# A change to a kernel

A Trainium2 kernel in raw Bass. Each change is traced through the code before it is run; then its result is given, and at the end why.

## The inputs

From the reference program:

~~~python
kernel_name = 'mk_seq_preln_d1_jaxref_r4_9b5737'
~~~

The reference program's inputs, by name, type and shape:

~~~text
L0_attn_x: float32 [8, 1024, 256]
L0_attn_mem: float32 [64, 256]
L0_attn_wq: float32 [256, 256]
L0_attn_wk: float32 [256, 256]
L0_attn_wv: float32 [256, 256]
L0_attn_wo: float32 [256, 256]
L0_attn_w1: float32 [1024, 256]
L0_attn_b1: float32 [1024]
L0_attn_w2: float32 [256, 1024]
L0_attn_b2: float32 [256]
L0_attn_lin1: float32 [256, 256]
L0_attn_lin2: float32 [256, 256]
L0_attn_alpha: float32 []
L0_attn_theta: float32 []
L0_ffn_gate_w: float32 [8, 256]
L0_ffn_gate_b: float32 [8]
L0_ffn_W1: float32 [8, 256, 1024]
L0_ffn_b1: float32 [8, 1024]
L0_ffn_W2: float32 [8, 1024, 256]
L0_ffn_b2: float32 [8, 256]
~~~

## The kernel

This version passes the check below. Parts that the changes do not touch are left out, as marked.

~~~python
import numpy as np
import concourse.bass as bass
from concourse import mybir
from concourse.alu_op_type import AluOpType as ALU
from contextlib import ExitStack
F32 = mybir.dt.float32
F32R = mybir.dt.float32r
BF16 = mybir.dt.bfloat16
I32 = mybir.dt.int32
U16 = mybir.dt.uint16
ACTF = mybir.ActivationFunctionType
AX = mybir.AxisListType
P = 128
B, S, D = 8, 1024, 256
HID = 1024
# ... lines 16 to 19 left out
GRP = 4
NGRP = NBLK // GRP
NPAIR = NBLK // 2
KC = D // P
HC = HID // P
# ... lines 25 to 29 left out
ROW = D + 4
# ... lines 31 to 35 left out
NCH = len(SIZES)
NZ = 3
OUTSIDE = 65536.0
SB = CAP // P
# ... lines 40 to 59 left out
    def at(self, *key):
        n = self.count.get(key if len(key) > 1 else key[0], 0)
        return self.sem, self.base + n * self.step if n else 0
# ... lines 63 to 69 left out
    def wait_ge(self, sem, value):
        if value > self.seen.get(sem.num, 0):
            self.engine.wait_ge(sem, value)
            self.seen[sem.num] = value
# ... lines 74 to 80 left out
class Shared:
    def __init__(self, sb):
        self.x = [sb(f"shared_x{i}", [P, GRP * D]) for i in range(2)]
        self.xT = [sb(f"shared_xT{i}", [P, KC * GRP * P]) for i in range(2)]
        self.w1 = sb("w1_h", [P, KC, HID], F32R), sb("w1_l", [P, KC, HID], F32R)
        self.keys = [sb(f"keys_{k}", [P, KC * 9 * P], F32R) for k in ("h", "l")]
        self.oT = sb("shared_oT", [P, KC * GRP * P])
    def w2T(self):
        return [t[:, 0:HC * D].rearrange("p (k d) -> p k d", d=D) for t in self.keys]
# ... lines 90 to 154 left out
def attention_phase(nc, io, sems, shared, next_xT, next_b1, oT_out):
    with ExitStack() as ctx:
# ... lines 157 to 161 left out
        def signal(name, events, step=1):
            made.append(Signal(sems, name, events, step))
            return made[-1]
# ... lines 165 to 169 left out
        neg_half = sb("neg_half", [P, GRP])
# ... lines 171 to 175 left out
        w1h, w1l = shared.w1
        xT = [t[:].rearrange("p (k t) -> p k t", k=KC) for t in shared.xT]
        xTh = [w1h[:, i].rearrange("p (k t) -> p k t", k=KC) for i in range(2)]
        xTl = [w1l[:, i].rearrange("p (k t) -> p k t", k=KC) for i in range(2)]
# ... lines 180 to 349 left out
        def scalar(e):
# ... lines 351 to 401 left out
            def round_w1(n):
                k, cols = n // 2, slice((n % 2) * (HID // 2), (n % 2 + 1) * (HID // 2))
                act.wait_ge(*w1_in[k].at(0))
                act.wait_ge(*final_use(NGRP - 2 + k))
                e.activation(w1h[:, k, cols], shared.x[k][:, cols], ACTF.Copy).then_inc(*w1_high(n))
# ... lines 407 to 436 left out
        def vector(e):
# ... lines 438 to 455 left out
            def norm_apply(G, part):
                s, src = G % 2, x_g[G % 2]
                dve.wait_ge(*rstd_made.at(G))
                dve.wait_ge(*xn_out[s].at(before(G), min(1, blocks(before(G)) - 1)))
                dve.wait_ge(*tx_done.at(before(G), min(1, blocks(before(G)) - 1)))
                for j in range(2 * part, 2 * part + 2):
                    i = e.tensor_scalar(xn[s][:, j], src[:, j], mv[s][:, j, 0:1], rstd[s][:, 1, j:j + 1],
                                        ALU.subtract, ALU.mult)
                if part:
                    i.then_inc(*xn_made(G))
# ... lines 466 to 517 left out
            both(norm_apply, 0)
# ... lines 519 to 524 left out
            for u in opening()[3:]:
                if u[0] == "stats":
                    both(norm_stats, u[1])
                elif u[0] == "apply":
                    both(norm_apply, u[1])
                else:
                    do[u[0]](*u[1:])
            for a in TURNS:
# ... lines 533 to 547 left out
                elif 0 <= a and G < NGRP and j < 3:
                    norm_apply(G, j - 1)
                if a in w2T_turns:
                    rest_w2T(w2T_turns.index(a))
        def gpsimd(e):
            pool = Engine(e)
            def root(G):
# ... lines 555 to 558 left out
                e.tensor_tensor(rstd[s][:, 1], rstd[s][:, 0], neg_half[:], ALU.pow).then_inc(*rstd_made(G))
# ... lines 560 to 576 left out
            def rest_w1(n):
                k, cols = n // 2, slice((n % 2) * (HID // 2), (n % 2 + 1) * (HID // 2))
                pool.wait_ge(*w1_high.at(n))
                e.tensor_tensor(w1l[:, k, cols], shared.x[k][:, cols], w1h[:, k, cols], ALU.subtract)
            e.memset(neg_half[:], -0.5).then_inc(*half_set(0))
# ... lines 582 to 676 left out
class Routed:
    def __init__(self, sb, sems):
# ... lines 679 to 681 left out
        self.w2 = sb("r_w2_h", [P, HC, D], F32R), sb("r_w2_l", [P, HC, D], F32R)
# ... lines 683 to 688 left out
    def scatter(self, e, io, k, C):
        for j in range(SIZES[C]):
            e.indirect_dma_start(
                io["xbuf_d"][k], bass.IndirectOffsetOnAxis(ap=self.slot[C % 2][:, k, j:j + 1], axis=0), self.rows[C % 3][:, j], None,
                bounds_check=NSLOT - 1, oob_is_err=False).then_inc(*self.out[k][C % 3](C, j))
# ... lines 694 to 700 left out
def gradient_banks():
    z = [("z", g, i) for g in range(TILES) for i in range(2)]
    out = [("hT", g, i) for g in range(2) for i in range(2)] + [("pred", 0), ("dT", 0)]
    for p in range(1, PAIRS):
# ... lines 705 to 712 left out
        g1 = [("g1", p - 1, t) for t in range(4)]
        out += g1 + [("pred", p)] if p < NPAIR else [("pred", p)] + g1[:2] + [("dT", p)] + g1[2:]
    out += [("dh", TILES - 1, i) for i in range(2)] + [(k, NPAIR, t) for k in ("g2", "g1") for t in range(4)]
# ... lines 716 to 733 left out
def gradient_phase(nc, io, sems, shared, halves, g1, g2, b1n, b2n, first_xT, b1_in, oT_out, chunk_in):
    with ExitStack() as ctx:
# ... lines 736 to 740 left out
        def signal(name, events, step=1):
            made.append(Signal(sems, name, events, step))
            return made[-1]
        hf = [sb(f"h_full{i}", [P, HID]) for i in range(2)]
        rest = [sb("silu_rest", [P, HID]), shared.oT]
        sp = shared.x + [sb(f"silu_slope{i}", [P, HID]) for i in (2, 3)]
        w1h, w1l = shared.w1
        w2Th, w2Tl = shared.w2T()
        w2h, w2l = sb("w2_h", [P, KC, HID], F32R), sb("w2_l", [P, KC, HID], F32R)
# ... lines 750 to 754 left out
        dz_sum = sb("dz_sum", [P, HID])
        db2 = sb("db2_parts", [P, KC, PAIRS])
        rates, b1c = sb("g_rates_sb", [P, 4]), sb("b1_col", [P, HC])
# ... lines 758 to 763 left out
        hh = [sb(f"h_h{i}", [P, HID], F32R) for i in range(2)]
        hl = [sb(f"h_l{i}", [P, HID], F32R) for i in range(2)]
        hT_f = [sb(f"hT_full{i}", [P, HID]) for i in range(2)]
        wordsT = [sb(f"h_wordsT{i}", [P, 2 * HC, P], U16) for i in range(2)]
        hTh, hTl = (t[:].rearrange("p (k t) -> p k t", k=HC) for t in halves)
        dzh = [sb(f"dz_h{i}", [P, HID], F32R) for i in range(2)]
        dzl = [sb(f"dz_l{i}", [P, HID], F32R) for i in range(2)]
# ... lines 771 to 776 left out
        kinds = {k: [u[1:] if len(u) > 2 else u[1] for u in z_use + other_use if u[0] == k]
                 for k in ("z", "hT", "pred", "dT", "dh", "g2", "g1")}
# ... lines 779 to 788 left out
        z_done, hT_done, pred_done, dT_done, dh_done, g2_done, g1_done = (
            signal(k + "_done", kinds[k]) for k in ("z", "hT", "pred", "dT", "dh", "g2", "g1"))
# ... lines 791 to 802 left out
        g2_added, g1_added = signal("g2_added", kinds["g2"]), signal("g1_added", kinds["g1"])
# ... lines 804 to 815 left out
        zeroed = signal("zeroed", ("g1", "dz", "g2"))
# ... lines 817 to 821 left out
        def freed(*u):
# ... lines 823 to 829 left out
            return {"hT": hT_low, "pred": dp_made, "dT": dp_low, "dh": dz_half,
                    "g2": g2_added, "g1": g1_added}[kind].at(*key)
# ... lines 832 to 837 left out
        old = [(g1[:, k], w1_v[:, k]) for k in range(2)]
        old += [(g2[:, 4 * k:4 * k + 4], w2T_v[:, 4 * k:4 * k + 4]) for k in range(2)]
        old_sb = [t[:] if n < 2 else t[:].rearrange("p (a b) -> p a b", b=D) for n, t in enumerate([sp[1], rest[1], hf[1], rest[0]])]
        def tensor(e):
            pe = Engine(e)
            def forward(p, b):
                g = 2 * p + b
                for i, hc in enumerate(cols):
                    pe.wait_ge(*seeded.at(g, i))
                    pe.wait_ge(*xT_low.at(p))
                    matmul_split(e, bank("z", g, i)[:], [(xTh[:, k, block[b]], xTl[:, k, block[b]]) for k in range(KC)],
                                 [(w1h[:, k, hc], w1l[:, k, hc]) for k in range(KC)], onto=True).then_inc(*z_done(g, i))
# ... lines 850 to 898 left out
            def accumulate_w1(p, t):
# ... lines 900 to 902 left out
                pe.wait_ge(*freed("g1", p, t))
                matmul_split(e, bank("g1", p, t)[:], [(xnh[s][:, b, k * P:(k + 1) * P], xnl[s][:, b, k * P:(k + 1) * P]) for b in range(n)],
                             [(dzh[b][:, hc], dzl[b][:, hc]) for b in range(n)]).then_inc(*g1_done(p, t))
            for i in range(ZBANKS):
                e.matmul(banks[i][:], w1h[:, 0, 0:P], w1h[:, 0, 0:512], start=True, stop=True).then_inc(*bits_set(i))
# ... lines 908 to 952 left out
            for k in range(HC):
                i = e.matmul(sums[:, k:k + 1], dz_sum[:, k * P:(k + 1) * P], rates[:, 0:1], start=True, stop=True)
            i.then_inc(*sums_done(0))
        def scalar(e):
# ... lines 957 to 973 left out
            def forward(p, b):
                g = 2 * p + b
                for i, hc in enumerate(cols):
# ... lines 977 to 980 left out
                    e.activation(sp[g % 4][:, hc], bank("z", g, i)[:], ACTF.Sigmoid).then_inc(*sig_half(g, i))
# ... lines 982 to 1102 left out
            for t in range(4):
                act.wait_ge(*g1_added.at(PAIRS - 1, t))
                e.activation(w1h[:, t // 2, cols[t % 2]], g1[:, t // 2, cols[t % 2]], ACTF.Copy).then_inc(*new_high(t))
        def vector(e):
# ... lines 1107 to 1185 left out
            def add_w1(p, t):
                dst = g1[:, t // 2, cols[t % 2]]
# ... lines 1188 to 1190 left out
                e.tensor_tensor(dst, bank("g1", p, t)[:], dst, ALU.add).then_inc(*g1_added(p, t))
# ... lines 1192 to 1202 left out
            def final_w1(t):
                dst = g1[:, t // 2, cols[t % 2]]
                dve.wait_ge(*g1_done.at(NPAIR, t))
                dve.wait_ge(*folded.at(t // 2))
                e.scalar_tensor_tensor(dst, bank("g1", NPAIR, t)[:], rates[:, 3:4], dst, ALU.mult, ALU.add).then_inc(*g1_added(NPAIR, t))
# ... lines 1208 to 1296 left out
            e.scalar_tensor_tensor(b1n[:], bank("sums")[:, 0:HC], rates[:, 3:4], b1c[:], ALU.mult, ALU.add)
            for t in range(4):
                k, hc = t // 2, cols[t % 2]
                dve.wait_ge(*new_high.at(t))
                e.tensor_tensor(w1l[:, k, hc], g1[:, k, hc], w1h[:, k, hc], ALU.subtract)
        def gpsimd(e):
# ... lines 1303 to 1326 left out
            e.memset(g1[:], 0.0).then_inc(*zeroed("g1"))
# ... lines 1328 to 1360 left out
        def sync(e):
# ... lines 1362 to 1391 left out
            sp_.wait_ge(*zeroed.at("g1"))
            sp_.wait_ge(*oT_in[1].at(1))
            for n in range(SLOTS // P // CLEAR):
                e.dma_start(xbuf_rows[n // parts_n][:, n % parts_n * width:(n % parts_n + 1) * width],
                            g1[:].rearrange("p a b -> p (a b)").bitcast(U16)[:, 0:width]).then_inc(*rows_out(n))
# ... lines 1397 to 1431 left out
    for C in range(NCH):
# ... lines 1433 to 1435 left out
def merge_phase(nc, io, sems, shared, routed, halves, g1, g2, b1n, b2n, chunk_in, first_w1, first_w2):
    with ExitStack() as ctx:
# ... lines 1438 to 1442 left out
        def signal(name, events, step=1, new=False):
            made.append(Signal(sems, name, events, step, new))
            return made[-1]
        w1h, w1l = shared.w1
        w2h, w2l = routed.w2
# ... lines 1448 to 1450 left out
        ident, before_f = routed.ident, sb("m_before_f", [P, P])
        earlier, ones = sb("m_before", [P, P], BF16), sb("m_ones", [P, P], BF16)
        experts = sb("expert_ids", [P, E])
        neg_half = sb("m_neg_half", [P, GRP])
# ... lines 1455 to 1462 left out
        hh, hl = sb("m_hh", [P, HC, T], F32R), sb("m_hl", [P, HC, T], F32R)
# ... lines 1464 to 1467 left out
        rows = routed.rows
# ... lines 1469 to 1474 left out
        spare = sb("m_spare", [P, 1])
# ... lines 1476 to 1481 left out
        sidx = routed.slot
# ... lines 1483 to 1493 left out
        hidden_of = [(C, t) for C in chunks for t in range(HC)]
# ... lines 1495 to 1528 left out
        e_w1_high = signal("m_e_w1_high", range(KC))
        exp_made = signal("m_exp_made", chunks)
        x1_made, x2_split = (signal(f"m_{n}", tails) for n in ("x1_made", "x2_split"))
        const_set = signal("m_const_set", range(6))
        h_low = signal("m_h_low", [(C, t) for C, t in hidden_of if t < HC - 1])
# ... lines 1534 to 1536 left out
        def freed(*u):
            n = turn[u] - 2
            if n < 0:
                return const_set.sem, 0
# ... lines 1541 to 1544 left out
        def earlier_hidden(C, t, n):
            i = HC * C + t - n
            return hidden_of[i] if i >= 0 else (-1, 0)
        def low_made(C, t):
            return h_low_last.at(C) if t == HC - 1 else h_low.at(C, t)
        def tensor(e):
            pe = Engine(e)
            def hidden(C, t):
# ... lines 1553 to 1555 left out
                matmul_split(e, ps_z[(HC * C + t) % NZ][:, 0:N], [(w1h[:, k, mc], w1l[:, k, mc]) for k in range(KC)],
# ... lines 1557 to 1575 left out
            def gate2_part(C, n):
# ... lines 1577 to 1579 left out
                pe.wait_ge(*h_made.at(C, HC - 1))
# ... lines 1581 to 1605 left out
            def sum_gate():
                pe.wait_ge(*gate_in.at(0))
                pe.wait_ge(*const_set.at(4))
# ... lines 1609 to 1611 left out
            def router(C, n):
                blocks = parts_of(C)[n]
                pe.wait_ge(*merged.at(C, n))
                pe.wait_ge(*gate_centred.at(0))
                pe.wait_ge(*lg_scaled.at(C - 1))
                if C == NCH - 1:
                    pe.wait_ge(*placed.at(C - 1, 1))
                for j in range(blocks.start, blocks.stop):
                    for k in range(KC):
                        i = e.matmul(ps_l[:, j * E:(j + 1) * E], ga[:, k, j * P:(j + 1) * P], gate_c[:, k], start=k == 0, stop=k == KC - 1)
                i.then_inc(*logits_done(C, n))
            def dispatch(C):
                pe.wait_ge(*chosen.at(C, 2))
                pe.wait_ge(*earlier_made.at(0))
                pe.wait_ge(*const_set.at(5))
                pe.wait_ge(*lg_scaled.at(C))
                n = SIZES[C]
                out = ps_c[:, 0:(n + 1) * n_hot].rearrange("p (j x) -> p j x", x=n_hot)
                ones_of = hot[:].rearrange("p j k x -> p j (k x)")
                e.matmul(out, earlier[:], ones_of[:, 0:n + 1], start=True, stop=False)
                for i in range(n):
                    x = e.matmul(out[:, i + 1:], ones[:], ones_of[:, i:i + 1].broadcast_to([P, n - i, n_hot]), start=False, stop=i == n - 1)
                x.then_inc(*counts_done(C))
            for C in chunks:
                tail, sent = C >= 1, C >= 2
                hidden(C, 0)
                hidden(C, 1)
                if tail:
                    gate2(C - 1)
                for t in (2, 3, 4, 5):
                    hidden(C, t)
                if tail:
                    residual(C - 1, 0)
                    router(C - 1, 0)
                hidden(C, 6)
                hidden(C, 7)
                gate1(C)
                if C == 0:
                    sum_gate()
                if sent:
                    dispatch(C - 2)
                memory_out(C, 0, 0)
                memory_out(C, 0, 1)
                memory_out(C, 1, 0)
                memory_out(C, 1, 1)
# ... lines 1657 to 1671 stand in the diff
            act = Engine(e)
            def hidden(C, t):
                r = (HC * C + t) % NZ
                act.wait_ge(*z_done.at(C, t))
                e.activation(sig[r][:, 0:SIZES[C] * P], ps_z[r][:, 0:SIZES[C] * P], ACTF.Sigmoid, bias=b1n[:, t:t + 1]).then_inc(*sig_made(C, t))
            def round_hidden(C, t):
                act.wait_ge(*h_made.at(C, t))
                act.wait_ge(*om_done.at(C - 1, 1))
                e.activation(hh[:, t, 0:SIZES[C] * P], hf[(HC * C + t) % NZ][:, 0:SIZES[C] * P], ACTF.Copy).then_inc(*h_high(C, t))
            def gate1(C, m):
                act.wait_ge(*merged_T.at(*final_part(C - 1)))
                act.wait_ge(*logits_done.at(*final_part(C - 1)))
                act.wait_ge(*gate1_done.at(C, m))
                e.activation(ga[:, m, 0:SIZES[C] * P], bank("gate1", C, m)[:, 0:SIZES[C] * P], ACTF.Sigmoid).then_inc(*gate1_made(C, m))
            def gate2_part(C, n):
                acc = part_bank(n)[:].rearrange("p (m t) -> p m t", m=KC)
                act.wait_ge(*merged.at(*final_part(C - 1)))
                act.wait_ge(*gate2_done.at(C, n))
                e.activation(gb[:, :, columns(parts_of(C)[n])], acc, ACTF.Sigmoid).then_inc(*gate2_made(C, n))
            def gate2(C):
                act.wait_ge(*merged.at(*final_part(C - 1)))
                for m in range(KC):
                    act.wait_ge(*gate2_done.at(C, m))
                    e.activation(gb[:, m, 0:SIZES[C] * P], bank("gate2", C, m)[:, 0:SIZES[C] * P], ACTF.Sigmoid).then_inc(*gate2_made(C, m))
# ... lines 1696 to 1704 left out
            def round_xT(C):
                act.wait_ge(*chunk_in[C % 2].at(C, final_pair(C)))
                act.wait_ge(*z_done.at(C - 1, HC - 1))
# ... lines 1708 to 1719 left out
                s, blocks = C % 2, parts_of(C)[n]
                act.wait_ge(*merged_T.at(C, n))
                act.wait_ge(*x1_out[s].at(C - 2))
                if C < NCH - 1:
                    act.wait_ge(*x2_made.at(*final_part(C - 2)))
                else:
                    act.wait_ge(*x2_made.at(C, n))
                e.activation(x1[s][:, blocks], ps_r[:, blocks], ACTF.Copy).then_inc(*x1_made(C, n))
            def split_x2(C, n):
                blocks = parts_of(C)[n]
                act.wait_ge(*x2_made.at(C, n))
                for k in range(TOPK):
                    act.wait_ge(*routed.landed(k, C - 3))
                e.activation(rows[C % 3][:, blocks, 0:2 * D].rearrange("p j (s n) -> p j s n", s=2),
                             x2[:, blocks].bitcast(U16).rearrange("p j (n s) -> p j s n", s=2), ACTF.Copy).then_inc(*x2_split(C, n))
            def exponent(C):
# ... lines 1736 to 1741 stand in the diff
                hidden(C, 1)
                round_hidden(C, 0)
                if tail:
                    gate2(C - 1)
                hidden(C, 2)
                round_hidden(C, 1)
                for t in (3, 4, 5):
                    hidden(C, t)
                    round_hidden(C, t - 1)
                    if (C, t) == (0, 3):
                        round_oT(0)
                    if (C, t) == (0, 4):
                        round_lin(0)
                    if (C, t) == (0, 5):
                        round_w2(0)
                hidden(C, 6)
                round_hidden(C, 5)
                if C == 0:
                    round_w2(1)
                hidden(C, 7)
                round_hidden(C, 6)
                gate1(C, 0)
                round_hidden(C, 7)
                if tail:
                    copy_x1(C - 1, 0)
                gate1(C, 1)
                if C == 0:
# ... lines 1769 to 1774 stand in the diff
                        act.wait_ge(*first_w1.at(0))
                        act.wait_ge(*z_done.at(NCH - 1, HC - 1))
                        e.activation(w1h[:, k], g1[:, k], ACTF.Copy).then_inc(*e_w1_high(k))
                if C + 1 < NCH:
# ... lines 1779 to 1789 stand in the diff
                r = slice(4 * k, 4 * k + 4)
                act.wait_ge(*first_w2.at(0))
                act.wait_ge(*om_done.at(NCH - 1, 1))
                e.activation(w2h[:, r], g2[:, r], ACTF.Copy)
            split_x2(NCH - 1, 0)
            exponent(NCH - 1)
            split_x2(NCH - 1, 1)
            for n in range(2):
                copy_x1(NCH - 1, n)
        def vector(e):
            dve = Engine(e)
            def hidden(C, t):
                r = (HC * C + t) % NZ
                dve.wait_ge(*sig_made.at(C, t))
                dve.wait_ge(*low_made(*earlier_hidden(C, t, NZ)))
                N = SIZES[C] * P
                e.scalar_tensor_tensor(hf[r][:, 0:N], ps_z[r][:, 0:N], b1n[:, t:t + 1], sig[r][:, 0:N], ALU.add, ALU.mult).then_inc(*h_made(C, t))
            def rest_hidden(C, t):
                dve.wait_ge(*h_high.at(C, t))
                N = SIZES[C] * P
                e.tensor_tensor(hl[:, t, 0:N], hf[(HC * C + t) % NZ][:, 0:N], hh[:, t, 0:N], ALU.subtract).then_inc(*h_low_last(C))
# ... lines 1811 to 1878 left out
            def norm_apply(C, n):
                y, blocks = sums(C), parts_of(C)[n]
                dve.wait_ge(*rstd_made.at(C, n))
                dve.wait_ge(*x2_split.at(*final_part(C - 1)))
                for j in range(blocks.start, blocks.stop):
                    i = e.tensor_scalar(x2[:, j], y[:, j], mv[:, j, 0:1], rstd[:, 1, j:j + 1], ALU.subtract, ALU.mult)
                i.then_inc(*x2_made(C, n))
                for k in range(TOPK):
                    dve.wait_ge(*routed.landed(k, C - 3))
                dve.wait_ge(*tokens_in.at(0))
                dve.wait_ge(*const_set.at(3))
                e.tensor_copy(routed.tails(C)[:, blocks, 0], tokens[:, C * GRP + blocks.start:C * GRP + blocks.stop]).then_inc(*numbered(C, n))
            def router(C):
                n, wide = SIZES[C], [P, SIZES[C], E]
                src = ps_l.rearrange("p (j x) -> p j x", x=E)
                dve.wait_ge(*logits_done.at(*final_part(C)))
                dve.wait_ge(*gate_b_in.at(0))
                dve.wait_ge(*chosen.at(C - 1, 0))
                dve.wait_ge(*shifted.at(C - 1, 0))
                dve.wait_ge(*rstd_made.at(*final_part(C)))
                e.tensor_tensor(lg[:, 0:n], src[:, 0:n], rstd[:, 1, 0:n].unsqueeze(2).broadcast_to(wide), ALU.mult).then_inc(*lg_scaled(C))
                dve.wait_ge(*lg_scaled.at(C))
                e.tensor_tensor(lg[:, 0:n], lg[:, 0:n], gate_b[:].unsqueeze(1).broadcast_to(wide), ALU.add).then_inc(*lg_made(C))
                dve.wait_ge(*lg_made.at(C))
                dve.wait_ge(*shifted.at(C - 1, 1))
                for j in range(n):
                    i = e.max(top[:, j], lg[:, j])
                i.then_inc(*lg_top(C))
            def shift(C):
                n, best = SIZES[C], top[:, 0:SIZES[C], 0:1]
                dve.wait_ge(*lg_top.at(C))
                dve.wait_ge(*exp_made.at(C - 1))
                e.tensor_tensor(below[:, 0:n, 0:E], lg[:, 0:n], best.broadcast_to([P, n, E]), ALU.subtract).then_inc(*shifted(C, 0))
                e.tensor_tensor(below[:, 0:n, E:], top[:, 0:n, 0:TOPK], best.broadcast_to([P, n, TOPK]), ALU.subtract).then_inc(*shifted(C, 1))
            def weigh(C):
                n = SIZES[C]
                dve.wait_ge(*exp_made.at(C))
                e.tensor_reduce(sm[:, 0, 0:n], pr[:, 0:n, 0:E], AX.X, ALU.add).then_inc(*weighed(C, 0))
                dve.wait_ge(*weighed.at(C, 0))
                e.reciprocal(sm[:, 1, 0:n], sm[:, 0, 0:n]).then_inc(*weighed(C, 1))
                dve.wait_ge(*weighed.at(C, 1))
                dve.wait_ge(*placed.at(C - 1, 7))
                e.tensor_tensor(top_p[:, 0:n], pr[:, 0:n, E:], sm[:, 1, 0:n].unsqueeze(2).broadcast_to([P, n, TOPK]),
                                ALU.mult).then_inc(*weighed(C, 2))
            def choose_experts(C):
                n, wide = SIZES[C], [P, SIZES[C], E]
                dve.wait_ge(*lg_top.at(C))
                for j in range(n):
                    i = e.max_index(idx[:, j], top[:, j], lg[:, j])
                i.then_inc(*chosen(C, 0))
                dve.wait_ge(*chosen.at(C, 0))
                dve.wait_ge(*placed.at(C - 1, 5))
                e.tensor_copy(idf[:, :, 0:n], idx[:, 0:n, 0:TOPK].rearrange("p j k -> p k j")).then_inc(*chosen(C, 1))
                dve.wait_ge(*chosen.at(C, 1))
                dve.wait_ge(*experts_in.at(0))
                dve.wait_ge(*counts_done.at(C - 1))
                dve.wait_ge(*placed.at(C - 1, 2))
                for k in range(TOPK):
                    i = e.tensor_tensor(hot[:, 0:n, k], experts[:].unsqueeze(1).broadcast_to(wide),
                                        idf[:, k, 0:n].unsqueeze(2).broadcast_to(wide), ALU.is_equal)
                i.then_inc(*chosen(C, 2))
            def dispatch(C):
                n, wide = SIZES[C], [P, SIZES[C], E]
                dve.wait_ge(*counts_done.at(C))
                dve.wait_ge(*const_set.at(2))
                dve.wait_ge(*placed.at(C - 1, 7))
                for k in range(TOPK):
                    src = ps_c[:, 0:n * n_hot].rearrange("p (j k x) -> p j k x", k=TOPK, x=E)[:, :, k]
                    i = e.tensor_tensor(pos_e[:, k, 0:n], src, counts[:, k].unsqueeze(1).broadcast_to(wide), ALU.add)
                i.then_inc(*placed(C, 0))
                dve.wait_ge(*placed.at(C, 0))
                e.tensor_tensor(counts[:], counts[:], ps_c[:, n * n_hot:(n + 1) * n_hot].rearrange("p (k x) -> p k x", x=E),
                                ALU.add).then_inc(*placed(C, 1))
                e.tensor_tensor(pos_e[:, :, 0:n], pos_e[:, :, 0:n], hot[:, 0:n].rearrange("p j k x -> p k j x"), ALU.mult).then_inc(*placed(C, 2))
                dve.wait_ge(*placed.at(C, 2))
                e.tensor_reduce(pos[:, :, 0:n], pos_e[:, :, 0:n], AX.X, ALU.add).then_inc(*placed(C, 3))
                dve.wait_ge(*placed.at(C, 3))
                e.tensor_scalar(keep[:, :, 0:n], pos[:, :, 0:n], float(CAP), None, ALU.is_lt).then_inc(*placed(C, 4))
                e.scalar_tensor_tensor(slots[:, :, 0:n], idf[:, :, 0:n], float(CAP), pos[:, :, 0:n], ALU.mult, ALU.add).then_inc(*placed(C, 5))
                dve.wait_ge(*placed.at(C, 4))
                e.tensor_scalar(slots2[:, :, 0:n], keep[:, :, 0:n], -OUTSIDE, OUTSIDE, ALU.mult, ALU.add).then_inc(*placed(C, 6))
                dve.wait_ge(*placed.at(C, 6))
                for k in range(TOPK):
                    dve.wait_ge(*routed.landed(k, C - 2))
                e.tensor_tensor(sidx[C % 2][:, :, 0:n], slots[:, :, 0:n], slots2[:, :, 0:n], ALU.add)
                dve.wait_ge(*const_set.at(3))
                dve.wait_ge(*weighed.at(C, 2))
                e.tensor_tensor(routed.tails(C)[:, 0:n, 1:1 + TOPK], top_p[:, 0:n],
                                keep[:, :, 0:n].rearrange("p k j -> p j k"), ALU.mult).then_inc(*placed(C, 7))
            for C in chunks:
                tail, sent = C >= 1, C >= 2
                hidden(C, 0)
                hidden(C, 1)
                if tail:
                    second_term(C - 1, 0)
                hidden(C, 2)
                if tail:
                    merge(C - 1, 0)
                for t in (3, 4, 5):
                    hidden(C, t)
                    if sent and t == 3:
                        weigh(C - 2)
                    if sent and t == 4:
                        choose_experts(C - 2)
                    if (C, t) == (0, 3):
                        rest_oT(0)
                    if (C, t) == (0, 4):
                        rest_lin(0)
                    if (C, t) == (0, 5):
                        rest_w2(0)
                hidden(C, 6)
                if C == 0:
                    rest_w2(1)
                hidden(C, 7)
                rest_hidden(C, 7)
                if sent:
                    dispatch(C - 2)
                if C == 0:
                    rest_lin(1)
                    dve.wait_ge(*before_in.at(0))
                    e.tensor_copy(earlier[:], before_f[:]).then_inc(*earlier_made(0))
# ... lines 2000 to 2023 stand in the diff
                merge(NCH - 1, n)
            for n in range(2):
                norm_stats(NCH - 1, n)
            norm_apply(NCH - 1, 0)
            router(NCH - 1)
            choose_experts(NCH - 1)
            shift(NCH - 1)
# ... lines 2031 to 2036 stand in the diff
                pool.wait_ge(*h_high.at(C, t))
                N = SIZES[C] * P
                e.tensor_tensor(hl[:, t, 0:N], hf[(HC * C + t) % NZ][:, 0:N], hh[:, t, 0:N], ALU.subtract).then_inc(*h_low(C, t))
            def root(C, n):
                blocks = parts_of(C)[n]
                pool.wait_ge(*var_made.at(C, n))
                pool.wait_ge(*const_set.at(1))
                e.tensor_tensor(rstd[:, 1, blocks], rstd[:, 0, blocks], neg_half[:, blocks], ALU.pow).then_inc(*rstd_made(C, n))
            def scatter(C, k):
                pool.wait_ge(*placed.at(C, 7))
                pool.wait_ge(*numbered.at(*final_part(C)))
                pool.wait_ge(*x2_split.at(*final_part(C)))
                routed.scatter(e, io, k, C)
            e.memset(ones[:], 1.0).then_inc(*const_set(0))
            e.memset(neg_half[:], -0.5).then_inc(*const_set(1))
            e.memset(counts[:], 0.0).then_inc(*const_set(2))
            for C in range(3):
                i = e.memset(routed.tails(C), 0.0)
            i.then_inc(*const_set(3))
            e.memset(ones_f[:], 1.0).then_inc(*const_set(4))
            e.memset(hot[:, GRP], 0.0).then_inc(*const_set(5))
            for C in chunks:
                for t in range(HC - 1):
                    rest_hidden(C, t)
                if C >= 1:
                    root(C - 1, 0)
                if C >= 2:
                    for k in range(TOPK):
                        scatter(C - 2, k)
            for n in range(2):
                root(NCH - 1, n)
            scatter(NCH - 2, 0)
            scatter(NCH - 1, 0)
        def sync(e):
            sp = Engine(e)
            def load_oT(C):
                sp.wait_ge(*merged.at(*final_part(C - 2)))
                for h, pair in chunk_pairs(C):
                    e.dma_start(oT[C % 2][:, :, 2 * h * P:(2 * h + 2) * P], io["oT_d"][pair]).then_inc(*oT_in[C % 2](C, h))
            def load_x(C):
                sp.wait_ge(*x_added.at(C - 2))
                e.dma_start(x_t[C % 2], io["xT"][C]).then_inc(*x_in[C % 2](C))
            def store_x1(C):
                sp.wait_ge(*x1_made.at(*final_part(C)))
                e.dma_start(x1_v[:, chunk_blocks(C)], x1[C % 2][:, 0:SIZES[C]]).then_inc(*x1_out[C % 2](C))
            load_oT(0)
            load_x(0)
            e.dma_start(gate[:], io["gateT"].rearrange("(c p) n -> p c n", p=P)).then_inc(*gate_in(0))
            e.dma_start(gate_b[:], io["gate_b"]).then_inc(*gate_b_in(0))
            e.dma_start(ident[:], io["ident"]).then_inc(*ident_in(0))
            e.dma_start(before_f[:], io["before"]).then_inc(*before_in(0))
            e.dma_start(experts[:], io["experts"]).then_inc(*experts_in(0))
# ... lines 2089 to 2091 left out
            for C in chunks:
# ... lines 2093 to 2098 left out
                if C == 0:
                    e.dma_start(g1[:], io["W1"][0].rearrange("(c p) n -> p c n", p=P)).then_inc(*first_w1(0))
# ... lines 2101 to 2116 left out
def expert_phase(nc, io, sems, shared, routed, s1, s2, w1_in, w2_in):
    with ExitStack() as ctx:
# ... lines 2119 to 2123 left out
        def signal(name, events, step=1, new=False):
            made.append(Signal(sems, name, events, step, new))
            return made[-1]
        ident, b1 = routed.ident, sb("e_b1", [P, E, HC])
        b2 = sb("e_b2", [P, E, D])
        w1h, w1l = shared.w1
        w2h, w2l = routed.w2
        tail = [sb(f"slot_tail{i}", [P, SB, ROW - D]) for i in range(2)]
# ... lines 2132 to 2137 left out
        hh, hl = sb("e_hh", [P, HC, CAP], F32R), sb("e_hl", [P, HC, CAP], F32R)
# ... lines 2139 to 2148 left out
        groups = [others if i else first for i in range(ROUNDS)]
        rounds = range(ROUNDS)
        ups = [(i, t) for i in rounds for t in range(HC)]
        halves_of = [(i, k) for i in rounds for k in range(2)]
        groups_of = [(i, n) for i in rounds for n in range(len(groups[i]))]
        rows_of = [(i, b) for i in rounds for b in range(SB)]
        b1_in, b2_in = (signal(f"e_{n}_in", [0], 16) for n in ("b1", "b2"))
        slots_in = [signal(f"slots_in{i}", [(r, b) for r in range(i or 2, ROUNDS, 2) for b in range(SB)], 16) for i in range(2)]
        first_in = [signal(f"first_slots_in{b}", [0], 16) for b in range(SB)]
        tail_in = [signal(f"slot_tail_in{i}", range(i, ROUNDS, 2), 16) for i in range(2)]
        rows_in, rows_out = (signal(n, rows_of, 16, new=True) for n in ("token_rows_in", "token_rows_out"))
        first_T, up_done, y_done = signal("e_first_T", range(len(groups[0]))), signal("up_done", ups), signal("e_y_done", rows_of)
        rows_made = signal("e_rows_made", rows_of)
        empty_made, token_made, prob_made = (signal(n, rounds) for n in ("empty_made", "token_made", "prob_made"))
        w1_low, w2_low = signal("e_w1_low", halves_of[2:]), signal("e_w2_low", halves_of)
        xT_low, h_high, h_low = signal("e_xT_low", groups_of), signal("e_h_high", ups), signal("e_h_low", ups)
        y_made = signal("y_made", rows_of)
        w1_high, w2_high = signal("e_w1_high", halves_of[2:]), signal("e_w2_high", halves_of[2:])
        joined, xT_high, h_full = signal("e_joined", groups_of[len(groups[0]):]), signal("e_xT_high", groups_of), signal("e_h_full", ups)
        cleared = signal("e_cleared", [0])
        by_act, by_dve = (0, 2, 4), (1, 3)
        act_joined, dve_joined = signal("e_act_joined", by_act), signal("e_dve_joined", by_dve)
        def before(i, t, n):
            return ups[HC * i + t - n] if HC * i + t >= n else (-1, 0)
        def final_group(i):
            return i, len(groups[i]) - 1
        def slots_of(i, n):
            bs = groups[i][n]
            return slice(bs[0] * P, (bs[-1] + 1) * P)
        def first_bank(n):
            return ps_x[:, 2 * D * n:] if n < 2 else ps_y[0]
        def first_view(n):
            bs = groups[0][n]
            src = first_bank(n)[:, 0:KC * len(bs) * P].rearrange("p (a m t) -> p m a t", m=KC, t=P)
            return slice(bs[0], bs[-1] + 1), src
        def turn(i, b):
            return ps_y[(SB * i + b) % 2][:, 0:D]
        def tensor(e):
            pe = Engine(e)
            def transpose_first(n):
                bs, out = groups[0][n], first_bank(n)
                for a, b in enumerate(bs):
                    pe.wait_ge(*(act_joined.at(b) if b in by_act else dve_joined.at(b)))
                    for m in range(KC):
                        x = e.transpose(out[:, (a * KC + m) * P:(a * KC + m + 1) * P], first_rows[:, b, m * P:(m + 1) * P], ident[:])
                x.then_inc(*first_T(n))
            def up(i, t):
                mc, out = slice(t * P, (t + 1) * P), ps_z[t % 2]
                pe.wait_ge(*w1_low.at(i, KC - 1))
                pe.wait_ge(*h_full.at(*before(i, t, 2)))
                for s in range(2):
                    pe.wait_ge(*xT_low.at(*((0, 1) if (i, s) == (0, 0) else final_group(i))))
                    cols = slice(s * HALF, (s + 1) * HALF)
                    x = matmul_split(e, out[:, s, 0:HALF], [(w1h[:, k, mc], w1l[:, k, mc]) for k in range(KC)],
                                     [(xh[:, k, cols], xl[:, k, cols]) for k in range(KC)])
                x.then_inc(*up_done(i, t))
            def down(i, b, half):
                rows_b, ks, out = slice(b * P, (b + 1) * P), range(4 * half, 4 * half + 4), turn(i, b)
                if half == 0:
                    n = SB * i + b - 2
                    pe.wait_ge(*y_made.at(n // SB, n % SB))
                pe.wait_ge(*h_low.at(i, ks[-1]))
                pe.wait_ge(*w2_low.at(i, half))
                x = matmul_split(e, out, [(hh[:, k, rows_b], hl[:, k, rows_b]) for k in ks],
                                 [(w2h[:, k], w2l[:, k]) for k in ks], half == 0, half == 1)
                if half:
                    x.then_inc(*y_done(i, b))
            for _ in range(8):
                e.matmul(ps_z[0][:, 0], w1h[:, 0, 0:P], w1h[:, 0, 0:512], start=True, stop=True)
            for n in range(len(groups[0])):
                transpose_first(n)
            for i in rounds:
                for t in range(HC):
# ... lines 2222 to 2229 left out
        def scalar(e):
            act = Engine(e)
            def round_w1(i):
                for k in range(KC):
                    act.wait_ge(*w1_in.at(i))
                    act.wait_ge(*up_done.at(i - 1, HC - 1))
                    e.activation(w1h[:, k], s1[:, k], ACTF.Copy).then_inc(*w1_high(i, k))
# ... lines 2237 to 2241 left out
            def round_slots(i, n):
# ... lines 2243 to 2250 left out
                act.wait_ge(*up_done.at(i - 1, HC - 1))
# ... lines 2252 to 2260 left out
            def up(i, t):
# ... lines 2262 to 2264 left out
                e.activation(hf[(HC * i + t) % NHF][:].rearrange("p (s n) -> p s n", s=2), ps_z[t % 2][:, :, 0:HALF],
# ... lines 2266 to 2272 left out
            for i in rounds:
                for t in range(HC):
# ... lines 2275 to 2281 left out
        def vector(e):
            dve = Engine(e)
            def rest_w1(i):
                for k in range(KC):
                    dve.wait_ge(*w1_high.at(i, k))
                    e.tensor_tensor(w1l[:, k], s1[:, k], w1h[:, k], ALU.subtract).then_inc(*w1_low(i, k))
# ... lines 2288 to 2292 left out
            def slot_tokens(i):
                x = tail[i % 2]
# ... lines 2295 to 2315 left out
            def up(i, t):
                h = hf[(HC * i + t) % NHF]
                dve.wait_ge(*h_full.at(i, t))
                dve.wait_ge(*y_done.at(i - 1, SB - 1))
                e.tensor_copy(hh[:, t], h[:]).then_inc(*h_high(i, t))
                dve.wait_ge(*h_high.at(i, t))
                e.tensor_tensor(hl[:, t], h[:], hh[:, t], ALU.subtract).then_inc(*h_low(i, t))
            def add_bias(i, b):
                dve.wait_ge(*rows_in.at(i, SB - 1))
                dve.wait_ge(*prob_made.at(i))
                dve.wait_ge(*b2_in.at(0))
                e.scalar_tensor_tensor(rows[:, b], b2[:, i % E], prob[i % 2][:, b:b + 1], rows[:, b],
                                       ALU.mult, ALU.add).then_inc(*rows_made(i, b))
            def weigh(i, b):
                dve.wait_ge(*y_done.at(i, b))
                dve.wait_ge(*rows_made.at(i, b))
                dve.wait_ge(*rows_out.at(i - 1, SB - 1))
                e.scalar_tensor_tensor(ys[:, b], turn(i, b), prob[i % 2][:, b:b + 1], rows[:, b], ALU.mult, ALU.add).then_inc(*y_made(i, b))
            for b in by_dve:
                join_first(b)
            for n in range(len(groups[0])):
                rest_first(n)
            slot_tokens(0)
            for k in range(2):
                rest_w2(0, k)
            for i in rounds:
                for t in range(HC):
                    up(i, t)
                    if i and t in (1, 3):
                        rest_w2(i, t // 2)
                if i + 1 < ROUNDS:
                    rest_w1(i + 1)
                add_bias(i, 0)
                weigh(i, 0)
                add_bias(i, 1)
                weigh(i, 1)
                if i + 1 < ROUNDS:
                    rest_slots(i + 1, 0)
                for b in range(2, SB):
                    add_bias(i, b)
                if i + 1 < ROUNDS:
                    slot_tokens(i + 1)
                weigh(i, 2)
                weigh(i, 3)
                if i + 1 < ROUNDS:
                    rest_slots(i + 1, 1)
                weigh(i, 4)
        def gpsimd(e):
# ... lines 2364 to 2373 left out
            def scatter(i):
                for b in range(SB):
                    pool.wait_ge(*y_made.at(i, b))
                    e.indirect_dma_start(
                        io["out"], bass.IndirectOffsetOnAxis(ap=token[i % 2][:, b:b + 1], axis=0), ys[:, b], None,
                        bounds_check=NT - 1, oob_is_err=False).then_inc(*rows_out(i, b))
            for C in range(NCH - 2, NCH):
                routed.scatter(e, io, 1, C)
            e.memset(rows[:], 0.0).then_inc(*cleared(0))
            for i in rounds:
                gather(i)
                scatter(i)
        def sync(e):
            sp = Engine(e)
            def load_slots(i):
                if i == 2:
                    for b in by_act:
                        sp.wait_ge(*act_joined.at(b))
                    for b in by_dve:
                        sp.wait_ge(*dve_joined.at(b))
                if i >= 3:
                    sp.wait_ge(*joined.at(*final_group(i - 2)))
                sp.wait_ge(*prob_made.at(i - 2))
                for C in range(NCH - 3, NCH):
                    sp.wait_ge(*routed.landed(i // E, C))
                x = x_v[i // E][i % E]
                for b in range(SB):
                    if i:
                        e.dma_start(words[i % 2][:, :, b * P:(b + 1) * P], x[:, b, 0:2 * D], transpose=True).then_inc(*slots_in[i % 2](i, b))
                    else:
                        e.dma_start(first_words[:, b], x[:, b, 0:2 * D]).then_inc(*first_in[b](0))
                e.dma_start(tail[i % 2][:].bitcast(U16), x[:, :, 2 * D:]).then_inc(*tail_in[i % 2](i))
            def load_w1(i):
                sp.wait_ge(*w1_low.at(i - 1, KC - 1))
                e.dma_start(s1[:], io["W1"][i % E].rearrange("(c p) n -> p c n", p=P)).then_inc(*w1_in(i))
            def load_w2(i):
                sp.wait_ge(*w2_low.at(i - 1, 1))
                e.dma_start(s2[:], io["W2"][i % E].rearrange("(c p) n -> p c n", p=P)).then_inc(*w2_in(i))
            load_slots(0)
            e.dma_start(b1[:], io["eb1"]).then_inc(*b1_in(0))
            e.dma_start(b2[:], io["eb2"]).then_inc(*b2_in(0))
            load_slots(1)
            load_w1(1)
            load_w2(1)
            for i in rounds:
                if i and i + 1 < ROUNDS:
                    load_w2(i + 1)
                if i + 2 < ROUNDS:
                    load_w1(i + 2)
                    load_slots(i + 2)
            sp.wait_ge(*rows_out.at(ROUNDS - 1, SB - 1))
        with nc.Block() as block:
            block.tensor(tensor)
            block.scalar(scalar)
# ... lines 2428 to 2431 left out
def build(nc, io):
# ... lines 2433 to 2436 left out
    with ExitStack() as ctx:
# ... lines 2438 to 2446 left out
        g1, g2 = sb("new_w1T", [P, KC, HID]), sb("new_w2T", [P, HC, D])
        b1n, b2n = sb("new_b1", [P, HC]), sb("new_b2", [P, KC])
        halves = [sb(f"halves_{k}", [P, HC * 2 * P], F32R) for k in ("h", "l")]
        gradient_phase(nc, io, sems, shared, halves, g1, g2, b1n, b2n, next_xT, next_b1, oT_out, chunk_in)
        routed = Routed(sb, sems)
        merge_phase(nc, io, sems, shared, routed, halves, g1, g2, b1n, b2n, chunk_in, w1_in, w2_in)
        expert_phase(nc, io, sems, shared, routed, g1, g2, w1_in, w2_in)
# ... lines 2454 to 2462 left out
def layouts(a):
# ... lines 2464 to 2469 left out
    io["w2"], io["b1"] = a["L0_attn_w2"], t(np.broadcast_to(a["L0_attn_b1"], (P, HID)))
    io["b1c"] = t(a["L0_attn_b1"].reshape(HC, P).T)
# ... lines 2472 to 2477 left out
    io["eb1"] = t(a["L0_ffn_b1"].reshape(E, HC, P).transpose(2, 0, 1))
# ... lines 2479 to 2497 left out
~~~

## The check

Each version is built for the chip and then run in the instruction-level simulator with its race detector on. The run must end, and the outputs must be finite and agree with the reference within bounds. A version can fail by a data race, a semaphore race, a deadlock, NaN or inf, wrong values, a read of memory that it has not written, or a refusal by the build. The simulator fills memory that was never written with NaN and refuses most reads of bytes that still belong to an earlier tile.

## Change 1, to the kernel above

~~~diff
--- before.py
+++ after.py
@@ -1657,15 +1657,15 @@
             def keep_busy(n):
                 for _ in range(n):
                     e.matmul(ps_z[2][:], shared.keys[0][:, 0:P], shared.keys[0][:, 0:512], start=True, stop=True)
+            dispatch(NCH - 2)
             gate2_part(NCH - 1, 0)
-            dispatch(NCH - 2)
             gate2_part(NCH - 1, 1)
             keep_busy(2)
             residual(NCH - 1, 0)
             router(NCH - 1, 0)
             residual(NCH - 1, 1)
             router(NCH - 1, 1)
-            keep_busy(14)
+            keep_busy(8)
             dispatch(NCH - 1)
             keep_busy(32)
         def scalar(e):
@@ -1736,6 +1736,9 @@
                 act.wait_ge(*shifted.at(C, 1))
                 act.wait_ge(*weighed.at(C - 1, 2))
                 e.activation(pr[:, 0:SIZES[C]], below[:, 0:SIZES[C]], ACTF.Exp).then_inc(*exp_made(C))
+            def load_sigmoid():
+                act.wait_ge(*const_set.at(1))
+                e.activation(spare[:], neg_half[:, 0:1], ACTF.Sigmoid)
             for C in chunks:
                 tail = C >= 1
                 hidden(C, 0)
@@ -1769,6 +1772,8 @@
                     round_lin(1)
                 if C + 1 < NCH:
                     round_xT(C + 1)
+                if tail:
+                    exponent(C - 1)
                 memory_out(C, 0)
                 if C == NCH - 1:
                     for k in range(KC):
@@ -1779,11 +1784,8 @@
                     round_oT(C + 1)
                 if tail:
                     split_x2(C - 1, 0)
+                    load_sigmoid()
                 memory_out(C, 1)
-                if tail:
-                    exponent(C - 1)
-            act.wait_ge(*const_set.at(1))
-            e.activation(spare[:], neg_half[:, 0:1], ACTF.Sigmoid)
             for n in range(2):
                 gate2_part(NCH - 1, n)
             for k in range(2):
@@ -2000,24 +2002,21 @@
                     centre_gate()
                 if tail:
                     norm_stats(C - 1, 0)
-                    norm_apply(C - 1, 0)
                 if C + 1 < NCH:
                     rest_xT(C + 1)
+                if tail:
+                    router(C - 1)
+                    shift(C - 1)
+                    norm_apply(C - 1, 0)
                 rest_om(C, 0)
                 if C + 1 < NCH:
                     rest_oT(C + 1)
                 first_term(C)
                 add_x(C)
                 if C == NCH - 1:
-                    for k in range(KC):
-                        dve.wait_ge(*e_w1_high.at(k))
-                        e.tensor_tensor(w1l[:, k], g1[:, k], w1h[:, k], ALU.subtract)
+                    choose_experts(NCH - 2)
+                    weigh(NCH - 2)
                 rest_om(C, 1)
-                if tail:
-                    router(C - 1)
-                    shift(C - 1)
-            choose_experts(NCH - 2)
-            weigh(NCH - 2)
             dispatch(NCH - 2)
             for n in range(2):
                 second_term(NCH - 1, n)
@@ -2031,6 +2030,10 @@
             norm_apply(NCH - 1, 1)
             weigh(NCH - 1)
             dispatch(NCH - 1)
+            dve.wait_ge(*routed.out[0][(NCH - 1) % 3].at(NCH - 1, 1))
+            for k in range(KC):
+                dve.wait_ge(*e_w1_high.at(k))
+                e.tensor_tensor(w1l[:, k], g1[:, k], w1h[:, k], ALU.subtract)
         def gpsimd(e):
             pool = Engine(e)
             def rest_hidden(C, t):
~~~

### Trace

1. The hunks in order.
 - PE tail: `dispatch(NCH - 2)` goes ahead of `gate2_part(NCH - 1, 0)`; touches `ps_c`, `counts_done`. `keep_busy(14)` becomes 8, on `ps_z[2]`.
 - ACT: new `load_sigmoid`, writing `spare` from `neg_half`.
 - ACT loop: `exponent(C - 1)` moves ahead of `memory_out(C, 0)`; touches `below`, `pr`, `exp_made`.
 - ACT loop: `load_sigmoid()` follows `split_x2(C - 1, 0)`; the old end-of-loop Sigmoid goes.
 - DVE loop: `router`, `shift` move ahead of `norm_apply(C - 1, 0)` and `rest_om(C, 0)`; `choose_experts(NCH - 2)` and `weigh(NCH - 2)` go before the last `rest_om(C, 1)`; the `w1l` subtraction leaves the loop.
 - DVE end: a wait on `routed.out[0][(NCH - 1) % 3].at(NCH - 1, 1)`, then the `w1l` subtraction.

2. Does the earlier PE `dispatch(NCH - 2)` close a cycle? It waits `chosen.at(C, 2)` and `lg_scaled.at(C)` with C = NCH-2. DVE makes `lg_scaled` in `router(NCH - 2)` and `chosen(.., 2)` in `choose_experts(NCH - 2)`, both inside its last loop trip, before `rest_om(C, 1)`. `choose_experts` waits `lg_top`, `placed(NCH-3, 5)` and `counts_done(NCH-3)`, all from the DVE and PE dispatch of NCH-3 in that trip. None needs `gate2_part`, so PE proceeds. The waits of lines 1577 to 1579 are left out.

3. Do `ps_l` and `ps_c` collide if they share a bank? In trip C, PE issues router(C-1) and then dispatch(C-2). DVE's `dispatch(C - 2)` waits `counts_done.at(C - 2)` and still precedes `router(C - 1)`, so the read of `ps_l` follows the last PE write of that trip. The next PE router waits `lg_scaled.at(C - 1)`, which DVE raises after its `ps_c` reads. At the end, `if C == NCH - 1` adds `placed.at(C - 1, 1)`. These waits order the printed pairs.

4. Does `router(C - 1)` in its new place wait for something later? Trip C = 1: `chosen.at(-1, 0)` and `shifted.at(-1, 0)` have value 0; `rstd_made(0)` comes from Pool's `root(0, 0)`, after `rest_hidden(1, 0..6)`, fed by ACT's rounding of trip 1. A middle trip, C = 5: `chosen(3, 0)` was raised at t == 4 of the same trip; `shifted(3, ..)` in trip 4. The last trip has the same form. PE's router(C-1, 0) sits ahead of hidden(C, 6). `norm_stats`, which feeds `root`, precedes `router`. No cycle.

5. Does `exponent(C - 1)` block ACT? It waits `shifted.at(C - 1, 1)` and `weighed.at(C - 2, 2)`. The second is raised by `weigh(C - 2)` at t == 3 of the same trip. The first comes after `rest_xT(C + 1)`, which needs ACT's `round_xT(C + 1)`, issued earlier. DVE asks ACT for nothing behind `exponent` until `rest_om(C, 0)`, which comes after `shift`. For the last trip `weigh(NCH - 2)` then finds `exp_made(NCH - 2)` raised before `memory_out(NCH-1, 0)`. ACT and DVE alternate without a knot.

6. Are reused tiles safe? `below` is rewritten by `shift(C - 1)` after `exp_made(C - 2)`. `pr` is rewritten after `weighed(C - 2, 2)`. `top` is rewritten after `chosen(C - 2, 0)` and `shifted(C - 2, 1)`. `rstd` is read by `router(C - 1)`, on DVE before the `var_made(C)` that lets Pool rewrite it. `x2` keeps `x2_split.at(*final_part(C - 1))` inside `norm_apply`. Each of these has its wait.

7. Is `load_sigmoid` legal and initialised? `neg_half` is written by Pool under `const_set(1)`, and the helper waits on it. `spare` is `[P, 1]`, output only. The `keep_busy` count only changes repeats into `ps_z[2]`, whose last hidden use precedes them: `gate2_part` waits `h_made.at(C, HC - 1)`. The Trainium skill's ScalarE page gives functions outside the active set garbage, but also says a load is inserted for each that needs one.

8. Does moving the subtraction lose data? `w1h` comes from ACT under `e_w1_high`, still waited per k. `g1` was filled under `first_w1`, which ACT waits before `e_w1_high`. The first printed rewrite of `g1` is `load_w1(1)`, in the next phase's function. PE reads of the old `w1l` end by `z_done(NCH - 1, HC - 1)`, on which ACT's copy depends. The bytes are right.

9. What increments can meet the new wait? `Signal.at` returns `self.base + n * self.step`, n being the ordinal of the key. `routed.scatter` does `for j in range(SIZES[C])`, each DMA with `.then_inc(*self.out[k][C % 3](C, j))`: one semaphore for every j, with no wait inside the loop. With step 16 (the Trainium skill's DMA rule) and X the count before this chunk, j = 0 and 1 bring it to X + 32, j = 2 and 3 to X + 64.

10. Is j = 1 the last? The definition of `SIZES` is left out, but the printed lines fix it. `tokens[:, C * GRP + blocks.start...]` starts every chunk at 4C, and 8 * 1024 / 128 is 64 blocks, so sixteen chunks of 4 fit. `gate2_part` of the final chunk views a part bank as KC = 2 by t; a full bank of 512 fp32 gives 256 tokens, two blocks a part, and that chunk has two parts. So SIZES[NCH-1] is 4, and at(NCH-1, 1) is a middle value.

11. Follow it through. Pool issues j = 0, 1, 2, 3 back to back after `placed(NCH - 1, 7)`. The wait is for X + 32. The Trainium skill's page on DMA says that each of up to 16 engines posts its own +1, and that two DMAs in flight sharing a semaphore let a wait pass before the earlier one has landed; it asks for one semaphore per in-flight slot. Here 12 increments from j = 0, 10 from j = 1 and 10 from j = 2 reach X + 32 as well. Issue order on Pool's queue does not order completions across 16 engines. Nothing between j = 1 and j = 2 waits.

12. Does the older use of the semaphore confuse it further? Chunk NCH-4 shares it by `C % 3`; `split_x2` waits `routed.landed(k, C - 3)` before the new scatter, so the base is settled. Only the current chunk's four DMAs mix.

13. Does the early pass harm values? What follows reads `g1` and `w1h`, not scattered rows, so outputs stay correct. No deadlock either: Pool's scatter needs `placed(NCH - 1, 7)`, issued by DVE just before the wait. The remaining fault is the wait itself.

14. Weighing: the reorderings keep their dependencies in the printed code. The new DVE wait on a middle count of a semaphore that four unordered DMAs raise is a wait different increments can meet, on every schedule where the scatters overlap. The forecast is a semaphore race; the remaining doubt is the unseen `SIZES`, since a last chunk of two blocks would make the value final.

Verdict before the run: it fails with a semaphore race (chance of passing: 24 in 100).

### Result

The version failed with a semaphore race.

~~~text
SemaphoreRace: DVE (I-24592) waits for semaphore $181 rows_out00_82 >= 352, which can be met by Pool (I-25263) (incremented it to 336), Pool (I-25266) (incremented it to 352) and also by Pool (I-25269) (incremented it to 368), Pool (I-25272) (incremented it to 384): on hardware the wait may pass after either.
~~~

## Trying a fix

Steps 9 to 11 found this fault. DVE (I-24592) waits for `rows_out00_82` >= 352, the value of `.at(NCH - 1, 1)`. The four Pool scatters leave 336, 352, 368 and 384, so 352 is a middle count. The repair must wait for 384, which `routed.landed(0, NCH - 1)` likely returns.

~~~diff
--- before.py
+++ after.py
@@ -2031,5 +2031,5 @@
             weigh(NCH - 1)
             dispatch(NCH - 1)
-            dve.wait_ge(*routed.out[0][(NCH - 1) % 3].at(NCH - 1, 1))
+            dve.wait_ge(*routed.landed(0, NCH - 1))
             for k in range(KC):
                 dve.wait_ge(*e_w1_high.at(k))
~~~

At 384 every increment of the four scatters is counted, so no later one on that semaphore can stand in for another. Pool issues all four without needing the DVE subtraction, so the longer wait should close no cycle. The new reliance is on the left-out body of `landed`, which other printed waits call with the same arguments. A fault hidden behind the stopped run, in the moved end of the phase or the expert phase, remains possible but unlikely. Chance of passing: 90 in 100.

The patched version passed the check.

The run confirms that the longer wait passes the check and closes no cycle; the patched version was not run on a chip. It cures the fault but gives up the start after two DMAs. "The repair must wait for 384" is too strong: the subtraction reads only `g1` and `w1h`, so dropping the wait would also end this race. The body of `landed` was a guess, marked "likely"; the pass agrees with it.

## Why change 1 failed

The rule is the one that step 11 cites: engines finish independently, and a wait on a semaphore shared by DMAs in flight can pass before the earlier DMA has landed. The increments of j = 2 and 3, which the wait for 352 did not count, were ordered neither after the wait nor after the increments that it counted. Before the change the subtraction waited for no scatter, only for `e_w1_high`.

On a chip the wait could indeed pass early, but the guarded subtraction reads only `g1` and `w1h`, both ordered by `e_w1_high`. By the code, harm to values is therefore unlikely (not run on a chip).

The trace in hindsight. The forecast was right, and steps 9 to 11 decided it.

One detail of step 2 is false: `lg_top(NCH - 2)` comes from DVE's `router(NCH - 2)`, not from a dispatch of NCH-3; that router runs earlier in the same trip, so the step's conclusion stands.

Step 10 rested on the left-out `SIZES` and an inferred bank width; the four increments in the message settle it at 4. The base of 320 also fits sixteen chunks of four: five earlier chunks share the semaphore, 5 * 4 * 16 = 320. Step 13's claim that values stay right agrees with the code, but the early pass itself was not run, since the checker stopped at the wait. Step 2 left the waits at the start of `gate2_part` open; the patched version keeps the new order on PE and ran to the end, so they close no cycle there.

To carry over. When a change adds a wait on a semaphore that several DMAs raise without a wait between them, check that the awaited value is the total of all those that can be in flight at the wait. A count partway is safe where every increment that it leaves out is ordered after the wait or after the increments that it counts.
